# A change to a kernel

A Trainium2 kernel in raw Bass. Each change is traced through the code before it is run; then its result is given, and at the end why.

## The inputs

From the reference program:

~~~python
kernel_name = 'mk_xattn_ffn_d1_seqx_r4_3314e6'
~~~

The reference program's inputs, by name, type and shape:

~~~text
x: float32 [4, 512, 256]
ctx_1024: float32 [4, 1024, 256]
L0_xattn_cos: float32 [1024, 32]
L0_xattn_sin: float32 [1024, 32]
L0_xattn_ln_lat_g: float32 [256]
L0_xattn_ln_lat_b: float32 [256]
L0_xattn_ln_ctx_g: float32 [256]
L0_xattn_ln_ctx_b: float32 [256]
L0_xattn_Wq: float32 [256, 1024]
L0_xattn_Wkv: float32 [256, 2048]
L0_xattn_Wo: float32 [1024, 256]
L0_xattn_bo: float32 [256]
L0_ffn_expert_sel: float32 [16, 256]
L0_ffn_keys: float32 [16, 256, 128]
L0_ffn_values: float32 [16, 128, 256]
~~~

## The kernel

This version passes the check below. Parts that the changes do not touch are left out, as marked.

~~~python
from contextlib import ExitStack
import concourse.bass as bass
from concourse import mybir
F32 = mybir.dt.float32
F32R = mybir.dt.float32r
ALU = mybir.AluOpType
ACT = mybir.ActivationFunctionType
P = 128
DMA = 16
B, NQ, D = 4, 512, 256
S = 1024
HEADS, DH = 16, 64
INNER = HEADS * DH
KT = D // P
PAIRS = HEADS // 2
NPAIR = B * PAIRS
STEPS = 8
ALL = B * NQ
EXPERTS, HID = 16, 128
CHUNKS = ALL // 512
PER = 512 // P
# ... lines 22 to 27 stand in the diff
TILES = B * S // P
EPS = 1e-5
# ... lines 30 to 35 stand in the diff
def wait(eng, sem, value):
    if isinstance(value, int) and value <= 0:
        return
    eng.wait_ge(sem, value)
# ... lines 40 to 43 left out
def shared_state(nc, st):
    def sb(name, shape, dt=F32):
        return st.enter_context(nc.sbuf_tensor(name, shape, dt))
    def sem(name):
        return st.enter_context(nc.semaphore(name))
    sh = Shared()
    sh.yT = sb("yT", [P, 2, ALL])
    sh.ident = sb("ident", [P, P])
    sh.x2_head = sb("x2_head", [P, PER, D])
    sh.xT_hi = sb("xT_hi", [P, 2, KT, NQ], F32R)
    sh.xT_lo = sb("xT_lo", [P, 2, KT, NQ], F32R)
# ... lines 55 to 60 left out
    sh.o_raw = sb("o_raw", [P, NQ])
    sh.den = sb("den", [P, NQ])
# ... lines 63 to 69 left out
    sh.w_raw = sb("w_raw", [P, 4 * D])
    sh.job_ps = [st.enter_context(nc.psum_tensor(f"job_ps{i}", [P, 512], F32)) for i in range(2)]
# ... lines 72 to 96 left out
def product(pe, out, terms, start=True, stop=True):
    for i, (lhsT, rhs) in enumerate(terms):
        mm = pe.matmul(out, lhsT, rhs, start=start and i == 0, stop=stop and i == len(terms) - 1)
    return mm
def project_y(pe, sh, n, mt, bank, w_hi, w_lo, par, at=WO_AT):
# ... lines 102 to 138 left out
def add_y(dve, sh, n, mt, bank, bias=None):
    wait(dve, sh.y_projected, 2 * n + 1 + mt)
    wait(dve, sh.y_added, 2 * n - 1 + mt)
    at = n // PAIRS * NQ
# ... lines 143 to 163 left out
def store_gates(sp, sh, sel_dram, c):
    wait(sp, sh.gate_ready, 2 * c + 2)
# ... lines 166 to 172 stand in the diff
        def sb(name, shape, dt=F32):
            return st.enter_context(nc.sbuf_tensor(name, shape, dt))
        def psum(name, shape):
            return st.enter_context(nc.psum_tensor(name, shape, F32))
        def sem(name):
            return st.enter_context(nc.semaphore(name))
        yT, ident, job_ps, x2_head = sh.yT, sh.ident, sh.job_ps, sh.x2_head
        xT_hi, xT_lo, ctxT_hi, ctxT_lo = sh.xT_hi, sh.xT_lo, sh.wide_hi, sh.wide_lo
        o_raw, den, k32, w_raw = sh.o_raw, sh.den, sh.k32, sh.w_raw
# ... lines 182 to 185 left out
        sin_sb = sb("sin_sb", [P, S])
        col_sb = sb("col_sb", [P, 10])
        ctx_raw = [sb(f"ctx_raw{i}", [P, D]) for i in range(2)]
        x_raw = sb("x_raw", [P, D])
        bn_c = sb("bn_c", [P, 6])
        bn_x = sb("bn_x", [P, 6])
        mv_c = [sb(f"mv_c{i}", [P, 2]) for i in range(2)]
# ... lines 193 to 199 stand in the diff
        ctx_n = sb("ctx_n", [P, D])
# ... lines 201 to 206 stand in the diff
        rstd_h = sb("rstd_h", [P, PER])
        w_hi = [sb("w_hi0", [P, WC], F32R), sh.w_hi1]
        w_lo = [sb("w_lo0", [P, WC], F32R), sh.w_lo1]
        wv_raw = sb("wv_raw", [P, KT * DUO])
        wv_hi = [sb(f"wv_hi{i}", [P, KT * DUO], F32R) for i in range(2)]
# ... lines 212 to 215 left out
        q_hi = [sb(f"q_hi{i}", [P, NQ], F32R) for i in range(2)]
        q_lo = [sb(f"q_lo{i}", [P, NQ], F32R) for i in range(2)]
        sh.o_hi = [sb("o_hi0", [P, NQ], F32R), sh.o_hi1]
        sh.o_lo = [sb("o_lo0", [P, NQ], F32R), sh.o_lo1]
        v_sb = [sb(f"v_sb{i}", [P, STEPS * DUO]) for i in range(2)]
# ... lines 221 to 223 left out
        score_ps = [psum(f"score_ps{i}", [P, 2, NQ]) for i in range(2)]
        o_ps = psum("o_ps", [P, NQ])
        side_ps = psum("side_ps", [P, NQ])
        consts_loaded = sem("consts_loaded")
        ident_zero = sem("ident_zero")
        sin_signed = sem("sin_signed")
        ones_ready = sem("ones_ready")
        cols_loaded = sem("cols_loaded")
# ... lines 232 to 237 stand in the diff
        power_ready = sem("power_ready")
        rstd_ready = sem("rstd_ready")
        normed = sem("normed")
        turned = sem("turned")
        affine_done = sem("affine_done")
        tile_hi = sem("tile_hi")
        tile_split = sem("tile_split")
        w_loaded = sem("w_loaded")
        w_hi_done = sem("w_hi_done")
        w_stored = sem("w_stored")
        w_fetched = sem("w_fetched")
        wv_loaded = sem("wv_loaded")
        wv_hi_done = sem("wv_hi_done")
        wv_split = sem("wv_split")
# ... lines 252 to 254 left out
        k_evac = sem("k_evac")
# ... lines 256 to 263 left out
        q_hi_done = sem("q_hi_done")
        q_split = sem("q_split")
        v_projected = sem("v_projected")
        v_stored = sem("v_stored")
# ... lines 268 to 281 left out
        head_rstd = sem("head_rstd")
# ... lines 283 to 288 left out
        g_lat, b_lat, g_ctx, b_ctx, bo = (col_sb[:, 2 * i:2 * i + 2] for i in range(5))
        def w_part(w, which, k):
            at = (which * KT + k) * P
            return w[:, at:at + P]
# ... lines 293 to 316 stand in the diff
        @block.sync
# ... lines 318 to 327 stand in the diff
                for which, src, off in ((0, Wq, 0), (1, Wkv, 0)):
                    at = which * KT * P
                    sp.dma_start(w_raw[:, at:at + KT * P].rearrange("c (k n) -> c k n", k=KT),
                                 src[:, w * P + off:(w + 1) * P + off].rearrange("(k c) n -> c k n", k=KT)
# ... lines 332 to 334 left out
            def load_v_weights(j):
                wait(sp, wv_split, j)
                sp.dma_start(wv_raw[:].rearrange("c (k n) -> c k n", k=KT),
                             Wkv[:, INNER + j * DUO:INNER + (j + 1) * DUO].rearrange("(k c) n -> c k n", k=KT)
                             ).then_inc(wv_loaded, DMA)
# ... lines 340 to 358 left out
            def swap_half(half):
                sp.wait_ge(k_evac, half + 1)
                for q in range(4):
                    a, b = 32 * q, 32 * (q ^ 1)
                    sp.dma_start(k_half(k_swap, half)[a:a + 32, :], k_half(k32, half)[b:b + 32, :]
                                 ).then_inc(half_swapped[half], DMA)
# ... lines 365 to 369 left out
                    sp.dma_start(k_swap[a:a + 32, :], k32[b:b + 32, :]).then_inc(k_swapped, DMA)
            def load_keys(lot):
# ... lines 372 to 400 stand in the diff
            store_v_pack(1)
            load_v_weights(2)
            def iteration(n):
                p = n + 1
                if p < NPAIR:
                    swap_k(p)
# ... lines 407 to 413 stand in the diff
                if n > 0:
                    turn_den(sp, sh, n - 1)
                if n + 3 < PAIRS:
# ... lines 417 to 454 left out
        def _(pool):
            pool.memset(ident[:], 0.0).then_inc(ident_zero, 1)
            pool.wait_ge(ident_zero, 1)
            pool.affine_select(out=ident[:], in_=ident[:], compare_op=ALU.not_equal, fill=1.0, base=0,
                               pattern=[[-1, P]], channel_multiplier=1).then_inc(ident_ready, 1)
            def rstd(t):
# ... lines 461 to 474 stand in the diff
                pool.tensor_copy(ctx_at(ctxT_hi, t), ctx_t32[:]).then_inc(tile_hi, 1)
                if has_x(t):
                    pool.tensor_copy(x_at(xT_hi, t), x_t32[:]).then_inc(tile_hi, 1)
                pool.wait_ge(tile_hi, blocks(t + 1))
                pool.tensor_tensor(ctx_at(ctxT_lo, t), ctx_t32[:], ctx_at(ctxT_hi, t),
                                   ALU.subtract).then_inc(tile_split, 1)
                if has_x(t):
                    pool.tensor_tensor(x_at(xT_lo, t), x_t32[:], x_at(xT_hi, t), ALU.subtract).then_inc(tile_split, 1)
            def split_weights(w):
                par = w % 2
                pool.wait_ge(w_loaded, 3 * DMA * (w + 1))
# ... lines 486 to 492 stand in the diff
                pool.tensor_tensor(w_lo[par][:], w_raw[:, 0:WC], w_hi[par][:], ALU.subtract).then_inc(w_split, 1)
            def split_v_weights(j):
                par = j % 2
# ... lines 496 to 502 stand in the diff
            def rope_times(p):
                pool.wait_ge(k_swapped, 4 * DMA * p)
                pool.tensor_tensor(k_swap[:], k_swap[:], sin_sb[:], ALU.mult).then_inc(k_times, 1)
            def rope_first(half):
                pool.wait_ge(half_swapped[half], 4 * DMA)
                part = k_half(k_swap, half)
# ... lines 509 to 515 stand in the diff
                    pool.tensor_scalar(x_nh[i], x2_head[:, i, :], mv_h[:, i, 0:1], rstd_h[:, i:i + 1],
                                       ALU.subtract, ALU.mult).then_inc(head_normed, 1)
            def split_keys(lot):
                pool.wait_ge(key_hi_done, lot + 1)
                pool.tensor_tensor(lot_part(ctxT_lo, lot), key_raw[lot][:], lot_part(ctxT_hi, lot),
                                   ALU.subtract).then_inc(sh.key_split, 1)
            for slot in range(2):
                pool.memset(var_sb[slot][:], 1.0).then_inc(power_ready, 1)
# ... lines 524 to 543 stand in the diff
                    rstd(t)
                if p < NPAIR:
                    rope_times(p)
                if n + 2 < PAIRS:
# ... lines 548 to 560 left out
        def _(pe):
            def split_terms(par, which, rhs_hi, rhs_lo):
                terms = []
                for k in range(KT):
                    hi, lo = w_part(w_hi[par], which, k), w_part(w_lo[par], which, k)
                    terms += [(hi, rhs_hi(k)), (hi, rhs_lo(k)), (lo, rhs_hi(k))]
                return terms
            def ctx_cols(t, p, half):
                return lambda k: t[:, p // PAIRS % 2, k, half * 512:(half + 1) * 512]
            def x_cols(t, p):
                return lambda k: t[:, p // PAIRS % 2, k, :]
            def turn_tile(t, bank, c_n, x_rows_):
                for k in range(KT):
                    tr = pe.transpose(bank[:, k * P:(k + 1) * P], c_n[:, k * P:(k + 1) * P], ident[:])
                if has_x(t):
                    for k in range(KT):
                        tr = pe.transpose(bank[:, D + k * P:D + (k + 1) * P], x_rows_[:, k * P:(k + 1) * P], ident[:])
                tr.then_inc(turned, 1)
# ... lines 579 to 583 left out
            def k_product(p, half):
                product(pe, job_ps[half][:], split_terms(p % 2, 1, ctx_cols(ctxT_hi, p, half),
                                                         ctx_cols(ctxT_lo, p, half))).then_inc(k_projected, 1)
# ... lines 587 to 593 stand in the diff
                elif FIRST_TILES + n <= TILES:
                    wait(pe, affine_done, blocks(FIRST_TILES + n))
                elif n in (25, 26):
                    pe.wait_ge(head_added, n - 24)
                elif n in (27, 28):
                    pe.wait_ge(head_split, n - 26)
                elif n == 29:
# ... lines 601 to 607 stand in the diff
                for i in range(2):
                    tile = 2 * j // PAIRS * STEPS + 2 * (f % FILLS) + i
                    terms = []
                    for k in range(KT):
                        c_hi, c_lo = ctx_at(ctxT_hi, tile)[:, k, :], ctx_at(ctxT_lo, tile)[:, k, :]
                        hi, lo = (w[par][:, k * DUO:(k + 1) * DUO] for w in (wv_hi, wv_lo))
                        terms += [(c_hi, hi), (c_hi, lo), (c_lo, hi)]
                    mm = product(pe, bank[:, i * DUO:(i + 1) * DUO], terms)
                mm.then_inc(v_projected, 1)
            def project_v(n, half):
# ... lines 618 to 624 stand in the diff
                        pe.wait_ge(wv_fetched, 2 * DMA * (j - DUOS + 1))
                else:
                    pe.wait_ge(q_split, n + 2)
                v_product(j, FILLS + 2 * n + half)
            def scores(n, s):
                g, par = STEPS * n + s, n % 2
                if s == 0:
# ... lines 632 to 638 stand in the diff
                terms = [(k_hi, q_hi), (k_lo, q_hi), (k_hi, q_lo)]
                for i, (k, q) in enumerate(terms):
                    for h in range(2):
                        rows = slice(DH * h, DH * h + DH)
# ... lines 643 to 656 left out
            def denominators(n, part):
# ... lines 658 to 662 left out
                for e in range(2):
                    for h in range(2):
                        at = DH * h + QUAD * e
# ... lines 666 to 675 stand in the diff
                        tr = pe.transpose(job_ps[1][:, i * D + mt * P:i * D + (mt + 1) * P],
                                          yT[:, mt, (t + i) * P:(t + i + 1) * P], ident[:])
                tr.then_inc(head_turned, 1)
            def head_turn_x(t):
                pe.wait_ge(head_normed, t + 2)
                for k in range(KT):
                    for i in range(2):
                        tr = pe.transpose(job_ps[1][:, (k * 2 + i) * P:(k * 2 + i + 1) * P],
# ... lines 684 to 709 stand in the diff
                for m in range(MACROS):
                    scores(n, 2 * m)
                    scores(n, 2 * m + 1)
# ... lines 713 to 718 stand in the diff
                    if m == 1 and n + 2 < NPAIR:
# ... lines 720 to 761 left out
        def _(act):
            def affine(t, bank, c_to, x_to):
                for k in range(KT):
                    a = act.activation(c_to[:, k, :], bank[:, k * P:(k + 1) * P], ACT.Identity,
                                       bias=b_ctx[:, k:k + 1], scale=g_ctx[:, k:k + 1])
                a.then_inc(affine_done, 1)
                if has_x(t):
                    for k in range(KT):
# ... lines 770 to 784 stand in the diff
                    act.wait_ge(k_split, p + 1)
                act.copy(k_half(k32, half), job_ps[half][:]).then_inc(k_evac, 1)
# ... lines 787 to 798 stand in the diff
                act.copy(k_hi[p % 2][:], k32[:]).then_inc(k_hi_done, 1)
# ... lines 800 to 812 left out
            def round_weights(w):
                act.wait_ge(w_loaded, 3 * DMA * (w + 1))
                act.copy(w_hi[w % 2][:], w_raw[:, 0:WC]).then_inc(w_hi_done, 2)
            def round_v_weights(j):
                act.wait_ge(wv_loaded, DMA * (j + 1))
                act.copy(wv_hi[j % 2][:], wv_raw[:]).then_inc(wv_hi_done, 1)
# ... lines 819 to 850 stand in the diff
                act.copy(xT_hi[:, 0, :, t * P:(t + 2) * P],
                         job_ps[1][:].rearrange("p (k n) -> p k n", k=KT)).then_inc(head_hi, 1)
            def round_keys(lot):
                act.wait_ge(q_projected, 3 * PAIRS if lot < 2 else NPAIR)
                act.wait_ge(keys_loaded, DMA * min(lot + 1, 2) if lot < 2 else 4 * DMA)
                act.copy(lot_part(ctxT_hi, lot), key_raw[lot][:]).then_inc(key_hi_done, 1)
            def iteration(n):
                p, t, j = n + 1, n + FIRST_TILES, n // 2 + 1
# ... lines 859 to 864 stand in the diff
                        if p < NPAIR:
                            evac_k(p, 0)
                            evac_k(p, 1)
                        if n > 0:
                            evac_o(n - 1)
                    if m == 1:
                        if p < NPAIR:
                            round_q(p)
                        if n + 2 < NPAIR:
                            store_v(j, FILLS + 2 * n)
                    if m == 2:
# ... lines 876 to 882 stand in the diff
                            head_round(2 * (n - 26))
                        if n == 28:
                            exp_gate(act, sh, 0, job_ps[1])
# ... lines 886 to 894 left out
            round_o(act, act.copy, sh, NPAIR - 2, 0)
            evac_o(NPAIR - 1)
        @block.vector
# ... lines 898 to 911 stand in the diff
                    dve.bn_stats(bn_x[:], x_rows).then_inc(bn_done, 1)
                dve.wait_ge(bn_done, blocks(t + 1))
                dve.tensor_copy(carry_dve[:], bn_c[:, 0:1])
                dve.bn_aggr(mv_c[slot][:], bn_c[:]).then_inc(aggregated, 1)
                if has_x(t):
                    dve.bn_aggr(mv_x[:], bn_x[:]).then_inc(aggregated, 1)
                dve.wait_ge(aggregated, blocks(t + 1))
                wait(dve, rstd_ready, t - 1)
                dve.tensor_scalar(var_sb[slot][:, 0:1], mv_c[slot][:, 1:2], EPS, None, ALU.add).then_inc(stats_ready, 1)
                if has_x(t):
                    dve.tensor_scalar(var_sb[slot][:, 1:2], mv_x[:, 1:2], 1.0 + EPS, EPS * EPS,
                                      ALU.mult, ALU.add).then_inc(stats_ready, 1)
# ... lines 924 to 938 stand in the diff
            def split_v_weights(j):
                dve.wait_ge(wv_hi_done, j + 1)
                dve.tensor_tensor(wv_lo[j % 2][:], wv_raw[:], wv_hi[j % 2][:], ALU.subtract).then_inc(wv_split, 1)
# ... lines 942 to 948 stand in the diff
                dve.tensor_tensor(k32[:], k32[:], cos_sb[:], ALU.mult).then_inc(k_times, 1)
# ... lines 950 to 955 left out
            def rope_first(half):
                dve.wait_ge(k_evac, half + 1)
                dve.wait_ge(half_swapped[half], 4 * DMA)
                part = k_half(k32, half)
                dve.tensor_tensor(part, part, k_half(cos_sb, half), ALU.mult).then_inc(half_times[half], 1)
                dve.wait_ge(half_times[half], 2)
                dve.tensor_tensor(part, part, k_half(k_swap, half), ALU.add).then_inc(k_roped, 1)
            def split_k_first(half):
                dve.wait_ge(k_hi_done, half + 1)
                dve.tensor_tensor(k_half(k_lo[0], half), k_half(k32, half), k_half(k_hi[0], half),
                                  ALU.subtract).then_inc(k_split, 1)
# ... lines 967 to 971 left out
            def sum_up(n, m):
                dve.wait_ge(clipped, STEPS * n + 2 * m + 2)
                wait(dve, den_ready, 2 * n - 1 + m // 2)
# ... lines 975 to 1002 stand in the diff
            dve.memset(raw(sh.sel_hi), 0.0).then_inc(sel_zero, 1)
# ... lines 1004 to 1035 left out
            def iteration(n):
                p, t = n + 1, n + FIRST_TILES
                for m in range(MACROS):
# ... lines 1039 to 1047 left out
                    if m == 0:
# ... lines 1049 to 1051 left out
                            split_o(dve, sh, n - 2, n % 2)
                        if n == 29:
# ... lines 1054 to 1060 stand in the diff
                        if n >= 2:
                            add_y(dve, sh, n - 2, 0, side_ps, bo)
# ... lines 1063 to 1084 left out
def ffn_phase(nc, sh, x, values, sel_dram, inv_dram, out):
    with ExitStack() as st:
        def sb(name, shape, dt=F32):
            return st.enter_context(nc.sbuf_tensor(name, shape, dt))
        def psum(name, shape):
            return st.enter_context(nc.psum_tensor(name, shape, F32))
        def sem(name):
            return st.enter_context(nc.semaphore(name))
# ... lines 1093 to 1095 left out
        GROUP = 4
        FIRST_SHIFT = 2
        EVAC_AT, LOGITS_AT, TURN_OUT_AT, LAST_Y_AT = FLAG, 9, 12, 14
        yT, ident, turn_ps = sh.yT, sh.ident, sh.job_ps
        xT_hi, xT_lo, key_hi, key_lo = sh.xT_hi, sh.xT_lo, sh.wide_hi, sh.wide_lo
# ... lines 1101 to 1109 left out
        rstd = [sb(f"rstd2{i}", [P, 1]) for i in range(2)]
        power = sb("power2", [P, 1])
# ... lines 1112 to 1135 left out
        rstd_ready = sem("rstd_ready2")
        normed = sem("normed2")
# ... lines 1138 to 1381 left out
            def normalize(t, slot):
                wait(dve, rstd_ready, t + 1)
                wait(dve, x_turned, t - 1)
                row = x2[:, bass.ds(t + PER, 1), :].rearrange("p a d -> p (a d)")
                dve.tensor_scalar(x_n[slot][:], row, mv[slot][:, 0:1], rstd[slot][:],
                                  ALU.subtract, ALU.mult).then_inc(normed, 1)
# ... lines 1388 to 1464 left out
    cols = np.concatenate([np.asarray(v).reshape(KT, P) for v in vectors], axis=0).T
# ... lines 1466 to 1490 left out
~~~

## The check

Each version is built for the chip and then run in the instruction-level simulator with its race detector on. The run must end, and the outputs must be finite and agree with the reference within bounds. A version can fail by a data race, a semaphore race, a deadlock, NaN or inf, wrong values, a read of memory that it has not written, or a refusal by the build. The simulator fills memory that was never written with NaN and refuses most reads of bytes that still belong to an earlier tile.

## Change 1, to the kernel above

~~~diff
--- before.py
+++ after.py
@@ -22,6 +22,7 @@
 WC = 2 * KT * P + D
 WO_AT = 2 * KT * P
 WO_LAG = 3
+LATE_X = 11
 DUO = 2 * P
 DUOS = PAIRS // 2
 FILLS = 4
@@ -30,6 +31,7 @@
 CLIP_HI = 59874.141715197816
 CLIP_LO = 1.670170079024566e-05
 FIRST_TILES = 10
+FIRST_DUOS = FIRST_TILES // 2
 MACROS = STEPS // 2
 QUAD = 32
 RING = 4
@@ -166,7 +168,8 @@
     dst = sel_dram[bass.ds(c, 1), :, :].rearrange("a e n -> (a e) n")
     sp.dma_start(dst, sh.gate[:]).then_inc(sh.gate_stored, DMA)
 def blocks(t):
-    return t + (t + 1) // 2
+    u = t - FIRST_TILES
+    return u + (u + 1) // 2 + (1 if t > LATE_X else 0)
 def attention_phase(nc, sh, x, ctx_in, cosT, sinT, cols, Wq, Wkv, Wo, selT, keys, values, sel_dram, packs, v_packs,
                     inv_dram):
     with ExitStack() as st:
@@ -193,7 +196,7 @@
         mv_x = sb("mv_x", [P, 2])
         var_sb = [sb(f"var_sb{i}", [P, 2]) for i in range(2)]
         rstd_sb = [sb(f"rstd_sb{i}", [P, 2]) for i in range(2)]
-        power = sb("power", [P, 2])
+        power = sb("power", [P, 4])
         carry_pool = sb("carry_pool", [P, 2])
         carry_dve = sb("carry_dve", [P, 1])
         carry_act = sb("carry_act", [P, 1])
@@ -201,6 +204,10 @@
         x_n = sb("x_n", [P, D])
         ctx_t32 = sb("ctx_t32", [P, KT, P])
         x_t32 = sb("x_t32", [P, KT, P])
+        first_bn = [sb(f"first_bn{i}", [P, 4, 6]) for i in range(2)]
+        first_mv = [sb(f"first_mv{i}", [P, 4, 2]) for i in range(2)]
+        first_var = [sb(f"first_var{i}", [P, 4]) for i in range(2)]
+        first_rstd = [sb(f"first_rstd{i}", [P, 4]) for i in range(2)]
         bn_h = sb("bn_h", [P, PER, 6])
         mv_h = sb("mv_h", [P, PER, 2])
         var_h = sb("var_h", [P, PER])
@@ -232,6 +239,15 @@
         rows_loaded = [sem(f"rows_loaded{i}") for i in range(3)]
         ctx_loaded = [sem(f"ctx_loaded{i}") for i in range(2)]
         x_loaded = sem("x_loaded")
+        first_bn_done = sem("first_bn_done")
+        first_aggregated = sem("first_aggregated")
+        first_stats = sem("first_stats")
+        first_rstd_ready = sem("first_rstd_ready")
+        first_normed = sem("first_normed")
+        first_turned = sem("first_turned")
+        first_affine = sem("first_affine")
+        first_hi = sem("first_hi")
+        first_split = sem("first_split")
         bn_done = sem("bn_done")
         stats_ready = sem("stats_ready")
         aggregated = sem("aggregated")
@@ -293,24 +309,37 @@
         x_nh = [ctx_n[:], ctx_raw[0][:], ctx_raw[1][:], ctx_t32[:].rearrange("p k n -> p (k n)")]
         rows_c = [p_[:].rearrange("p j (i d) -> p (j i) d", d=D) for p_ in probs[:2]]
         rows_x = p_sum[0][:].rearrange("p j (i d) -> p (j i) d", d=D)
-        first_cn = [x2_head[:, i, :] for i in range(2)]
-        first_xn = [den[:, i * D:(i + 1) * D] for i in range(2)]
-        first_ct = [x2_head[:, 2 + i, :].rearrange("p (k n) -> p k n", k=KT) for i in range(2)]
-        first_xt = [o_raw[:, i * D:(i + 1) * D].rearrange("p (k n) -> p k n", k=KT) for i in range(2)]
+        first_cn = [x2_head[:, 2 * i:2 * i + 2, :] for i in range(2)]
+        first_xn = [t[:].rearrange("p (i d) -> p i d", d=D) for t in (den, o_raw)]
+        first_ct = [yT[:, 0, i * NQ:(i + 1) * NQ].rearrange("p (k n) -> p k n", k=KT) for i in range(2)]
+        first_xt = [yT[:, 1, i * NQ:(i + 1) * NQ].rearrange("p (k n) -> p k n", k=KT) for i in range(2)]
         key_raw = [w_raw, w_raw, k_swap, cos_sb]
         def lot_part(t, lot):
             return t[:, lot // 2, lot % 2, :]
         def ctx_at(t, tile):
             return t[:, tile // STEPS % 2, :, tile % STEPS * P:(tile % STEPS + 1) * P]
+        def x_index(tile):
+            return STEPS // 2 if tile == LATE_X else tile // 2
         def x_at(t, tile):
-            i = tile % STEPS // 2
-            return t[:, tile // STEPS % 2, :, i * P:(i + 1) * P]
+            i = x_index(tile)
+            return t[:, i // PER % 2, :, i % PER * P:(i % PER + 1) * P]
         def has_x(tile):
-            return tile % 2 == 0
+            return tile % 2 == 0 or tile == LATE_X
+        def duo_x(d):
+            return d < PER // 2
+        def duo_cols(t, d):
+            at = 2 * d % STEPS * P
+            return t[:, 2 * d // STEPS % 2, :, at:at + DUO]
+        def duo_banks(d):
+            if d < 2:
+                return score_ps[d][:, 0, :], score_ps[d][:, 1, :]
+            return (o_ps if d == 2 else side_ps)[:], None
         def fill_bank(f):
+            if f < 2:
+                return score_ps[1][:, f, :]
             if f < FILLS:
-                return (o_ps, side_ps)[f % 2]
-            return job_ps[1 - f % 2]
+                return (o_ps, side_ps)[f % 2][:]
+            return job_ps[1 - f % 2][:]
         def k_half(t, half):
             return t[:, half * 512:(half + 1) * 512]
         block = st.enter_context(nc.Block())
@@ -318,10 +347,11 @@
         def _(sp):
             def load_tile(t):
                 if t >= FIRST_TILES:
-                    sp.wait_ge(normed, blocks(t - 1))
+                    sp.wait_ge(first_normed, FIRST_DUOS)
+                    wait(sp, normed, blocks(t if t in (LATE_X, LATE_X + 1) else t - 1))
                 sp.dma_start(ctx_raw[t % 2][:], ctx_in[t * P:(t + 1) * P, :]).then_inc(ctx_loaded[t % 2], DMA)
-                if has_x(t):
-                    i = t // 2
+                if t >= FIRST_TILES and has_x(t):
+                    i = x_index(t)
                     sp.dma_start(x_raw[:], x[i * P:(i + 1) * P, :]).then_inc(x_loaded, DMA)
             def load_weights(w):
                 wait(sp, w_split, w)
@@ -372,29 +402,30 @@
                 k, e = lot // 2, 8 * (lot % 2)
                 sp.dma_start(key_raw[lot][:].rearrange("p (e h) -> p e h", h=HID),
                              keys[e:e + 8, k * P:(k + 1) * P, :].rearrange("e d h -> d e h")).then_inc(keys_loaded, DMA)
-            sp.dma_start(rows_c[0][:, 0, :], ctx_in[0:P, :]).then_inc(rows_loaded[0], DMA)
-            sp.dma_start(rows_x[:, 0, :], x[0:P, :]).then_inc(rows_loaded[0], DMA)
-            sp.dma_start(col_sb[:], cols).then_inc(cols_loaded, DMA)
-            sp.dma_start(rows_c[0][:, 1:4, :], ctx_in[P:4 * P, :].rearrange("(t p) d -> p t d", p=P)
-                         ).then_inc(rows_loaded[1], DMA)
-            sp.dma_start(rows_x[:, 1:4, :], x[P:4 * P, :].rearrange("(t p) d -> p t d", p=P)
-                         ).then_inc(rows_loaded[1], DMA)
+            for i in range(2):
+                two = slice(2 * i, 2 * i + 2)
+                sp.dma_start(rows_c[0][:, two, :], ctx_in[2 * i * P:(2 * i + 2) * P, :].rearrange("(t p) d -> p t d", p=P)
+                             ).then_inc(rows_loaded[i], DMA)
+                sp.dma_start(rows_x[:, two, :], x[2 * i * P:(2 * i + 2) * P, :].rearrange("(t p) d -> p t d", p=P)
+                             ).then_inc(rows_loaded[i], DMA)
+                if i == 0:
+                    sp.dma_start(col_sb[:], cols).then_inc(cols_loaded, DMA)
             load_weights(0)
-            load_v_weights(0)
             sp.dma_start(rows_c[1], ctx_in[4 * P:8 * P, :].rearrange("(t p) d -> p t d", p=P)
                          ).then_inc(rows_loaded[2], DMA)
+            load_v_weights(0)
             for q in range(4):
                 rows = slice(32 * q, 32 * q + 32)
                 sp.dma_start(cos_sb[rows, :], cosT).then_inc(consts_loaded, DMA)
                 sp.dma_start(sin_sb[rows, :], sinT).then_inc(consts_loaded, DMA)
             load_tile(8)
             load_tile(9)
+            swap_half(0)
             load_weights(1)
             load_v_weights(1)
-            swap_half(0)
-            swap_half(1)
             store_pack(0)
             store_v_pack(0)
+            swap_half(1)
             load_tile(FIRST_TILES)
             load_weights(2)
             store_pack(1)
@@ -407,7 +438,7 @@
                 if n + FIRST_TILES + 1 < TILES:
                     load_tile(n + FIRST_TILES + 1)
                 if n == 1:
-                    sp.wait_ge(tile_split, blocks(FIRST_TILES))
+                    sp.wait_ge(first_turned, FIRST_DUOS)
                     sp.dma_start(x2_head[:], x[0:512, :].rearrange("(t p) d -> p t d", p=P)).then_inc(head_loaded, DMA)
                     for k in range(KT):
                         sp.dma_start(sh.sel_w[:, k, :], selT[k * P:(k + 1) * P, :]).then_inc(head_loaded, DMA)
@@ -461,14 +492,20 @@
                 slot = t % 2
                 pool.wait_ge(stats_ready, blocks(t + 1))
                 wait(pool, normed, blocks(t - 1))
-                pool.tensor_tensor(rstd_sb[slot][:], var_sb[slot][:], power[:], ALU.pow).then_inc(rstd_ready, 1)
-            def split_first(t):
-                pool.wait_ge(tile_hi, blocks(t + 1))
-                pool.tensor_tensor(ctx_at(ctxT_lo, t), first_ct[t % 2], ctx_at(ctxT_hi, t),
-                                   ALU.subtract).then_inc(tile_split, 1)
-                if has_x(t):
-                    pool.tensor_tensor(x_at(xT_lo, t), first_xt[t // 2 % 2], x_at(xT_hi, t),
-                                       ALU.subtract).then_inc(tile_split, 1)
+                pool.tensor_tensor(rstd_sb[slot][:], var_sb[slot][:], power[:, 0:2], ALU.pow).then_inc(rstd_ready, 1)
+            def rstd_first(d):
+                pool.wait_ge(first_stats, d + 1)
+                wait(pool, first_normed, d - 1)
+                w = 4 if duo_x(d) else 2
+                pool.tensor_tensor(first_rstd[d % 2][:, 0:w], first_var[d % 2][:, 0:w], power[:, 0:w],
+                                   ALU.pow).then_inc(first_rstd_ready, 1)
+            def split_first(d):
+                pool.wait_ge(first_hi, d + 1)
+                last = pool.tensor_tensor(duo_cols(ctxT_lo, d), first_ct[d % 2], duo_cols(ctxT_hi, d), ALU.subtract)
+                if duo_x(d):
+                    last = pool.tensor_tensor(xT_lo[:, 0, :, d * DUO:(d + 1) * DUO], first_xt[d % 2],
+                                            xT_hi[:, 0, :, d * DUO:(d + 1) * DUO], ALU.subtract)
+                last.then_inc(first_split, 1)
             def split_tile(t):
                 pool.wait_ge(affine_done, blocks(t + 1))
                 wait(pool, q_projected, PAIRS * (t // STEPS - 1))
@@ -486,7 +523,7 @@
                 pool.wait_ge(q_projected, w - 1)
                 wait(pool, y_projected, 2 * (w - WO_LAG - 1))
                 pool.wait_ge(w_stored, 2 * DMA * (w - 1))
-                pool.tensor_tensor(carry_pool[:], power[:], power[:], ALU.add)
+                pool.tensor_tensor(carry_pool[:], power[:, 0:2], power[:, 0:2], ALU.add)
                 pool.tensor_copy(w_hi[par][:, 0:WC // 2], w_raw[:, 0:WC // 2]).then_inc(w_hi_done, 1)
                 pool.tensor_copy(w_hi[par][:, WC // 2:], w_raw[:, WC // 2:WC]).then_inc(w_hi_done, 1)
                 pool.wait_ge(w_hi_done, 2 * (w + 1))
@@ -496,7 +533,7 @@
                 pool.wait_ge(wv_loaded, DMA * (j + 1))
                 pool.wait_ge(v_projected, FILLS * (j - 1))
                 pool.wait_ge(wv_stored, 2 * DMA * (j - 1))
-                pool.tensor_tensor(carry_pool[:], power[:], power[:], ALU.add)
+                pool.tensor_tensor(carry_pool[:], power[:, 0:2], power[:, 0:2], ALU.add)
                 pool.tensor_copy(wv_hi[par][:], wv_raw[:]).then_inc(wv_hi_done, 1)
                 pool.wait_ge(wv_hi_done, j + 1)
                 pool.tensor_tensor(wv_lo[par][:], wv_raw[:], wv_hi[par][:], ALU.subtract).then_inc(wv_split, 1)
@@ -509,7 +546,7 @@
                 pool.tensor_tensor(part, part, k_half(sin_sb, half), ALU.mult).then_inc(half_times[half], 1)
             def head_norm(t):
                 pool.wait_ge(head_stats, t + 2)
-                pool.tensor_tensor(rstd_h[:, t:t + 2], var_h[:, t:t + 2], power[:], ALU.pow).then_inc(head_rstd, 1)
+                pool.tensor_tensor(rstd_h[:, t:t + 2], var_h[:, t:t + 2], power[:, 0:2], ALU.pow).then_inc(head_rstd, 1)
                 pool.wait_ge(head_rstd, t // 2 + 1)
                 pool.wait_ge(tile_split, blocks(TILES))
                 for i in (t, t + 1):
@@ -524,20 +561,19 @@
             pool.memset(power[:], -0.5).then_inc(power_ready, 1)
             pool.wait_ge(power_ready, 3)
             pool.memset(ones[:], 1.0).then_inc(ones_ready, 1)
-            for t in range(STEPS):
-                rstd(t)
-                if t >= 2:
-                    split_first(t - 2)
-                if t == 6:
-                    pool.wait_ge(sin_signed, 2)
-                    rope_first(0)
-            split_first(STEPS - 2)
-            rstd(STEPS)
-            split_first(STEPS - 1)
-            rstd(STEPS + 1)
+            rstd_first(0)
+            rstd_first(1)
+            split_first(0)
+            rstd_first(2)
+            split_first(1)
+            rstd_first(3)
+            split_first(2)
+            split_first(3)
+            pool.wait_ge(sin_signed, 2)
+            rope_first(0)
+            rstd_first(4)
             rope_first(1)
-            split_first(STEPS)
-            split_first(STEPS + 1)
+            split_first(4)
             def iteration(n):
                 t, p = n + FIRST_TILES, n + 1
                 if t < TILES:
@@ -587,7 +623,9 @@
             def project_k(p, half):
                 n = p - 1
                 if half == 0:
-                    pe.wait_ge(tile_split, blocks(STEPS * (p // PAIRS + 1)))
+                    pe.wait_ge(first_split, FIRST_DUOS if p >= PAIRS else STEPS // 2)
+                    if p >= PAIRS:
+                        pe.wait_ge(tile_split, blocks(STEPS * (p // PAIRS + 1)))
                     pack_ready(p)
                     if p // 2 <= DUOS * B - 1:
                         pe.wait_ge(v_stored, min(FILLS + 2 * n, FILLS * NPAIR // 2))
@@ -601,7 +639,7 @@
                     pe.wait_ge(sh.gate_exp, 1)
                 k_product(p, half)
             def q_product(p):
-                product(pe, job_ps[0][:], split_terms(p % 2, 0, x_cols(xT_hi, p), x_cols(xT_lo, p))
+                product(pe, job_ps[1 if p == 0 else 0][:], split_terms(p % 2, 0, x_cols(xT_hi, p), x_cols(xT_lo, p))
                         ).then_inc(q_projected, 1)
             def v_product(j, f):
                 par, bank = j % 2, fill_bank(f)
@@ -618,7 +656,9 @@
                 j = n // 2 + 1
                 if half == 0:
                     pe.wait_ge(k_evac, 2 * n + 4)
-                    pe.wait_ge(tile_split, blocks(STEPS * (2 * j // PAIRS + 1)))
+                    if j >= DUOS:
+                        pe.wait_ge(first_split, FIRST_DUOS)
+                        pe.wait_ge(tile_split, blocks(STEPS * (2 * j // PAIRS + 1)))
                     if j < DUOS:
                         pe.wait_ge(wv_split, j + 1)
                     else:
@@ -632,7 +672,7 @@
                     pe.wait_ge(k_split, n + 2 if n > 0 else 1)
                     pe.wait_ge(q_split, n + 1)
                 if n == 0 and s == 1:
-                    pe.wait_ge(affine_done, blocks(FIRST_TILES))
+                    pe.wait_ge(v_stored, 2)
                 if n == 0 and s == STEPS // 2:
                     pe.wait_ge(k_split, 2)
                 wait(pe, exp_done, g - 1)
@@ -666,10 +706,16 @@
                         mm = pe.matmul(side_ps[at:at + QUAD, :], ones[:], p_sum[2 * part + e][:, h, :],
                                        start=(part == 0), stop=(part == 1))
                 mm.then_inc(den_ready, 1)
-            def turn_first(t):
-                pe.wait_ge(normed, blocks(t + 1))
-                wait(pe, affine_done, blocks(t - 1))
-                turn_tile(t, score_ps[t // STEPS][:, t % 2, :], first_cn[t % 2], first_xn[t // 2 % 2])
+            def turn_first(d):
+                pe.wait_ge(first_normed, d + 1)
+                c_bank, x_bank = duo_banks(d)
+                for bank, rows in ((c_bank, first_cn[d % 2]), (x_bank, first_xn[d % 2])):
+                    if bank is not None:
+                        for k in range(KT):
+                            for i in range(2):
+                                tr = pe.transpose(bank[:, (2 * k + i) * P:(2 * k + i + 1) * P],
+                                                  rows[:, i, k * P:(k + 1) * P], ident[:])
+                tr.then_inc(first_turned, 1)
             def head_turn_y(t):
                 for i in range(2):
                     for mt in range(2):
@@ -684,26 +730,24 @@
                                           x_nh[t + i][:, k * P:(k + 1) * P], ident[:])
                 tr.then_inc(head_x_turned, 1)
             pe.wait_ge(ident_ready, 1)
-            for t in range(5):
-                turn_first(t)
-            pe.wait_ge(tile_split, blocks(4))
+            turn_first(0)
+            turn_first(1)
+            turn_first(2)
+            pe.wait_ge(first_split, 1)
+            pe.wait_ge(wv_split, 1)
+            pe.wait_ge(first_affine, 2)
+            v_product(0, 0)
+            pe.wait_ge(first_split, 2)
             pe.wait_ge(w_split, 1)
             k_product(0, 0)
-            turn_first(5)
-            pe.wait_ge(wv_split, 1)
-            v_product(0, 0)
-            turn_first(6)
+            q_product(0)
+            turn_first(3)
             v_product(0, 1)
-            turn_first(7)
-            pe.wait_ge(tile_split, blocks(8))
+            pe.wait_ge(first_split, 4)
+            pe.wait_ge(q_split, 1)
             k_product(0, 1)
-            pe.wait_ge(k_evac, 1)
-            q_product(0)
-            turn_first(STEPS)
-            pe.wait_ge(v_stored, 1)
             v_product(0, 2)
-            turn_first(STEPS + 1)
-            pe.wait_ge(v_stored, 2)
+            pe.wait_ge(first_affine, 4)
             v_product(0, 3)
             def iteration(n):
                 p, t = n + 1, n + FIRST_TILES
@@ -713,6 +757,9 @@
                     if m == 0 and p < NPAIR:
                         project_k(p, 0)
                         project_k(p, 1)
+                    if n == 0 and m == 1:
+                        pe.wait_ge(v_stored, FILLS)
+                        turn_first(FIRST_DUOS - 1)
                     if m == 1 and p < NPAIR:
                         pe.wait_ge(k_evac, 2 * p + 1)
                         q_product(p)
@@ -770,15 +817,23 @@
                         a = act.activation(x_to[:, k, :], bank[:, D + k * P:D + (k + 1) * P], ACT.Identity,
                                            bias=b_lat[:, k:k + 1], scale=g_lat[:, k:k + 1])
                     a.then_inc(affine_done, 1)
-            def affine_first(t):
-                act.wait_ge(turned, t + 1)
-                wait(act, tile_split, blocks(t - 1))
-                c_to, x_to = first_ct[t % 2], first_xt[t // 2 % 2]
-                affine(t, score_ps[t // STEPS][:, t % 2, :], c_to, x_to)
-                act.wait_ge(affine_done, blocks(t + 1))
-                act.copy(ctx_at(ctxT_hi, t), c_to).then_inc(tile_hi, 1)
-                if has_x(t):
-                    act.copy(x_at(xT_hi, t), x_to).then_inc(tile_hi, 1)
+            def affine_first(d):
+                act.wait_ge(first_turned, d + 1)
+                wait(act, first_split, d - 1)
+                c_bank, x_bank = duo_banks(d)
+                for k in range(KT):
+                    last = act.activation(first_ct[d % 2][:, k, :], c_bank[:, k * DUO:(k + 1) * DUO], ACT.Identity,
+                                          bias=b_ctx[:, k:k + 1], scale=g_ctx[:, k:k + 1])
+                if duo_x(d):
+                    for k in range(KT):
+                        last = act.activation(first_xt[d % 2][:, k, :], x_bank[:, k * DUO:(k + 1) * DUO], ACT.Identity,
+                                              bias=b_lat[:, k:k + 1], scale=g_lat[:, k:k + 1])
+                last.then_inc(first_affine, 1)
+                act.wait_ge(first_affine, d + 1)
+                last = act.copy(duo_cols(ctxT_hi, d), first_ct[d % 2])
+                if duo_x(d):
+                    last = act.copy(xT_hi[:, 0, :, d * DUO:(d + 1) * DUO], first_xt[d % 2])
+                last.then_inc(first_hi, 1)
             def evac_k(p, half):
                 act.wait_ge(k_projected, 2 * p + 1 + half)
                 if p > 0:
@@ -787,12 +842,12 @@
             def round_q(p):
                 act.wait_ge(q_projected, p + 1)
                 wait(act, scores_ready, STEPS * (p - 1))
-                act.copy(q_hi[p % 2][:], job_ps[0][:]).then_inc(q_hi_done, 1)
+                act.copy(q_hi[p % 2][:], job_ps[1 if p == 0 else 0][:]).then_inc(q_hi_done, 1)
             def store_v(j, f):
                 act.wait_ge(v_projected, f + 1)
                 wait(act, pv_done, STEPS * 2 * (j - 1))
                 at = f % FILLS * 512
-                act.copy(v_sb[j % 2][:, at:at + 512], fill_bank(f)[:]).then_inc(v_stored, 1)
+                act.copy(v_sb[j % 2][:, at:at + 512], fill_bank(f)).then_inc(v_stored, 1)
             def round_k(p):
                 act.wait_ge(k_roped, p + 2)
                 wait(act, scores_ready, STEPS * (p - 1))
@@ -819,32 +874,22 @@
             act.wait_ge(power_ready, 3)
             act.activation(carry_act[:], power[:, 0:1], ACT.Exp)
             act.wait_ge(cols_loaded, DMA)
-            affine_first(0)
-            affine_first(1)
-            round_weights(0)
-            affine_first(2)
-            affine_first(3)
-            round_v_weights(0)
-            affine_first(4)
-            evac_k(0, 0)
-            affine_first(5)
-            store_v(0, 0)
             def round_k_first(half):
                 act.wait_ge(k_roped, half + 1)
                 act.copy(k_half(k_hi[0], half), k_half(k32, half)).then_inc(k_hi_done, 1)
-            affine_first(6)
+            affine_first(0)
+            affine_first(1)
+            affine_first(2)
+            store_v(0, 0)
+            evac_k(0, 0)
+            round_q(0)
+            affine_first(3)
             store_v(0, 1)
+            evac_k(0, 1)
             round_k_first(0)
-            affine_first(7)
-            evac_k(0, 1)
-            round_q(0)
-            affine_first(STEPS)
             store_v(0, 2)
+            store_v(0, 3)
             round_weights(1)
-            store_v(0, 3)
-            affine_first(STEPS + 1)
-            round_k_first(1)
-            round_v_weights(1)
             def head_round(t):
                 act.wait_ge(q_projected, 3 * PAIRS)
                 act.wait_ge(head_x_turned, t // 2 + 1)
@@ -859,6 +904,11 @@
                 for m in range(MACROS):
                     exp(n, 2 * m)
                     exp(n, 2 * m + 1)
+                    if n == 0 and m == 0:
+                        round_v_weights(1)
+                        round_k_first(1)
+                    if n == 0 and m == 1:
+                        affine_first(FIRST_DUOS - 1)
                     if m == 0:
                         if n >= 2:
                             round_o(act, act.copy, sh, n - 2, n % 2)
@@ -876,7 +926,7 @@
                         if p < NPAIR:
                             round_k(p)
                         if t < TILES:
-                            act.wait_ge(turned, t + 1)
+                            act.wait_ge(turned, t - FIRST_TILES + 1)
                             wait(act, tile_split, blocks(t))
                             affine(t, job_ps[1], ctx_t32, x_t32)
                         if n in (26, 27):
@@ -898,14 +948,10 @@
         def _(dve):
             def stats(t):
                 slot = t % 2
-                if t < STEPS:
-                    dve.wait_ge(rows_loaded[0 if t == 0 else 1 if t < 4 else 2], DMA if t >= 4 else 2 * DMA)
-                    c_rows, x_rows = rows_c[t // 4][:, t % 4, :], rows_x[:, t // 2, :]
-                else:
-                    dve.wait_ge(ctx_loaded[slot], DMA * ((t - STEPS) // 2 + 1))
-                    if has_x(t):
-                        dve.wait_ge(x_loaded, DMA * ((t - STEPS) // 2 + 1))
-                    c_rows, x_rows = ctx_raw[slot][:], x_raw[:]
+                dve.wait_ge(ctx_loaded[slot], DMA * ((t - STEPS) // 2 + 1))
+                if has_x(t):
+                    dve.wait_ge(x_loaded, DMA * (blocks(t) - (t - FIRST_TILES) + 1))
+                c_rows, x_rows = ctx_raw[slot][:], x_raw[:]
                 wait(dve, aggregated, blocks(t))
                 dve.bn_stats(bn_c[:], c_rows).then_inc(bn_done, 1)
                 if has_x(t):
@@ -924,15 +970,63 @@
             def normalize(t, c_to, x_to):
                 dve.wait_ge(rstd_ready, t + 1)
                 slot = t % 2
-                if t < STEPS:
-                    c_rows, x_rows = rows_c[t // 4][:, t % 4, :], rows_x[:, t // 2, :]
-                else:
-                    c_rows, x_rows = ctx_raw[slot][:], x_raw[:]
+                c_rows, x_rows = ctx_raw[slot][:], x_raw[:]
                 dve.tensor_scalar(c_to, c_rows, mv_c[slot][:, 0:1], rstd_sb[slot][:, 0:1],
                                   ALU.subtract, ALU.mult).then_inc(normed, 1)
                 if has_x(t):
                     dve.tensor_scalar(x_to, x_rows, mv_x[:, 0:1], rstd_sb[slot][:, 1:2],
                                       ALU.subtract, ALU.mult).then_inc(normed, 1)
+            def duo_rows(d):
+                if d < FIRST_DUOS - 1:
+                    return [rows_c[d // 2][:, 2 * d % 4 + i, :] for i in range(2)]
+                return [t[:] for t in ctx_raw]
+            def stats_first(d):
+                slot, width = d % 2, 4 if duo_x(d) else 2
+                if d < 2:
+                    dve.wait_ge(rows_loaded[d], 2 * DMA)
+                elif d < FIRST_DUOS - 1:
+                    dve.wait_ge(rows_loaded[2], DMA)
+                else:
+                    for i in range(2):
+                        dve.wait_ge(ctx_loaded[i], DMA)
+                rows = duo_rows(d)
+                if duo_x(d):
+                    rows = rows + [rows_x[:, 2 * d + i, :] for i in range(2)]
+                for i in range(width):
+                    last = dve.bn_stats(first_bn[slot][:, i, :], rows[i])
+                last.then_inc(first_bn_done, 1)
+                dve.wait_ge(first_bn_done, d + 1)
+                for i in range(width):
+                    last = dve.bn_aggr(first_mv[slot][:, i, :], first_bn[slot][:, i, :])
+                last.then_inc(first_aggregated, 1)
+                dve.wait_ge(first_aggregated, d + 1)
+                wait(dve, first_rstd_ready, d - 1)
+                last = dve.tensor_scalar(first_var[slot][:, 0:2], first_mv[slot][:, 0:2, 1], EPS, None, ALU.add)
+                if duo_x(d):
+                    last = dve.tensor_scalar(first_var[slot][:, 2:4], first_mv[slot][:, 2:4, 1], 1.0 + EPS, EPS * EPS,
+                                             ALU.mult, ALU.add)
+                last.then_inc(first_stats, 1)
+            def normalize_first(d):
+                slot = d % 2
+                dve.wait_ge(first_rstd_ready, d + 1)
+                wait(dve, first_turned, d - 1)
+                for i, rows in enumerate(duo_rows(d)):
+                    last = dve.tensor_scalar(first_cn[slot][:, i, :], rows, first_mv[slot][:, i, 0:1],
+                                             first_rstd[slot][:, i:i + 1], ALU.subtract, ALU.mult)
+                if duo_x(d):
+                    for i in range(2):
+                        last = dve.tensor_scalar(first_xn[slot][:, i, :], rows_x[:, 2 * d + i, :],
+                                                 first_mv[slot][:, 2 + i, 0:1], first_rstd[slot][:, 2 + i:3 + i],
+                                                 ALU.subtract, ALU.mult)
+                last.then_inc(first_normed, 1)
+            def round_weights():
+                dve.wait_ge(w_loaded, 3 * DMA)
+                dve.tensor_copy(w_hi[0][:], w_raw[:, 0:WC]).then_inc(w_hi_done, 2)
+                split_weights(0)
+            def round_v_weights():
+                dve.wait_ge(wv_loaded, DMA)
+                dve.tensor_copy(wv_hi[0][:], wv_raw[:]).then_inc(wv_hi_done, 1)
+                split_v_weights(0)
             def split_weights(w):
                 dve.wait_ge(w_hi_done, 2 * (w + 1))
                 dve.tensor_tensor(w_lo[w % 2][:], w_raw[:, 0:WC], w_hi[w % 2][:], ALU.subtract).then_inc(w_split, 1)
@@ -942,7 +1036,7 @@
             def split_q(p):
                 dve.wait_ge(q_hi_done, p + 1)
                 wait(dve, scores_ready, STEPS * (p - 1))
-                dve.tensor_tensor(q_lo[p % 2][:], job_ps[0][:], q_hi[p % 2][:], ALU.subtract).then_inc(q_split, 1)
+                dve.tensor_tensor(q_lo[p % 2][:], job_ps[1 if p == 0 else 0][:], q_hi[p % 2][:], ALU.subtract).then_inc(q_split, 1)
             def rope_times(p):
                 dve.wait_ge(k_evac, 2 * p + 2)
                 dve.wait_ge(k_swapped, 4 * DMA * p)
@@ -975,28 +1069,26 @@
                 first, second = (probs[(2 * m + j) % RING][:] for j in range(2))
                 dve.tensor_tensor(p_sum[m][:], first, second, ALU.add).then_inc(summed_up, 1)
             dve.wait_ge(power_ready, 3)
-            stats(0)
-            for t in range(FIRST_TILES):
-                if t + 1 < FIRST_TILES:
-                    stats(t + 1)
-                wait(dve, turned, t - 1)
-                normalize(t, first_cn[t % 2], first_xn[t // 2 % 2])
-                if t == 2:
-                    split_weights(0)
-                if t == 4:
-                    split_v_weights(0)
-                if t == 5:
-                    dve.wait_ge(consts_loaded, 8 * DMA)
-                    for q in (0, 2):
-                        rows = slice(32 * q, 32 * q + 32)
-                        dve.tensor_scalar(sin_sb[rows, :], sin_sb[rows, :], -1.0, None, ALU.mult).then_inc(sin_signed, 1)
-                if t == 6:
-                    rope_first(0)
-                if t == 7:
-                    split_k_first(0)
-                if t == 8:
-                    split_q(0)
-                    rope_first(1)
+            stats_first(0)
+            normalize_first(0)
+            stats_first(1)
+            normalize_first(1)
+            stats_first(2)
+            round_weights()
+            normalize_first(2)
+            stats_first(3)
+            round_v_weights()
+            normalize_first(3)
+            dve.wait_ge(consts_loaded, 8 * DMA)
+            for q in (0, 2):
+                rows = slice(32 * q, 32 * q + 32)
+                dve.tensor_scalar(sin_sb[rows, :], sin_sb[rows, :], -1.0, None, ALU.mult).then_inc(sin_signed, 1)
+            split_q(0)
+            stats_first(4)
+            rope_first(0)
+            split_k_first(0)
+            normalize_first(4)
+            rope_first(1)
             split_weights(1)
             split_k_first(1)
             split_v_weights(1)
@@ -1054,7 +1146,7 @@
                             invert_gate(dve, sh, 0, 0)
                     if m == 1:
                         if t < TILES:
-                            dve.wait_ge(turned, t)
+                            wait(dve, turned, t - FIRST_TILES)
                             normalize(t, ctx_n[:], x_n[:])
                         if n > 0:
                             invert_den(dve, sh, n - 1)
~~~

### Trace

1. The hunks, in order:
   - Constants LATE_X and FIRST_DUOS. `blocks` is rebased to count from tile 10.
   - `power` widens to 4 columns. New SBUF tensors `first_bn`, `first_mv`, `first_var`, `first_rstd`. Nine new `first_*` semaphores.
   - `first_cn`/`first_xn`/`first_ct`/`first_xt` become two-tile views on `x2_head`, `den`, `o_raw`, `yT`. `x_index`, `duo_cols`, `duo_banks` and `fill_bank` are added or changed.
   - SP: `load_tile` waits, `rows_loaded` regrouped, load order, `head_loaded` guard.
   - Pool: `rstd` slices `power`; `rstd_first`, `split_first`; carry slices; new prologue.
   - PE: waits in `project_k`, `project_v`, `scores`; `q_product(0)` in `job_ps[1]`; `turn_first`; new prologue; duo 4 turned in iteration 0.
   - ACT: `affine_first(d)`, `round_q`, `store_v`, prologue, and the `turned` wait rebased.
   - DVE: `stats` loses its first-tile branch; `stats_first`, `normalize_first`, `round_weights`, `round_v_weights`; prologue; the `turned` wait rebased.

2. `blocks`: blocks(10)=0, blocks(11)=1+1=2, blocks(12)=2+1+1=4, blocks(13)=3+2+1=6. Tiles 10, 11 and 12 each have an x part, so two increments per tile fit. blocks(16)=6+3+1=10: c increments 6, x tiles 10, 11, 12, 14 give 4, total 10. The `x_loaded` multiples are 1 for t=10 and 2-1+1=2 for t=11. These agree.

3. Space and operands. Per partition the new tensors hold 2*(96+32+16+16)+8 = 328 bytes, which is small. `first_mv[slot][:, 0:2, 1]` is a strided SBUF read on VectorE, and `pow` on Pool reads only SBUF. `power[:]` is still filled by one memset. Legal.

4. DVE first duos: does `first_bn` or `first_mv` of slot 0 get overwritten too early? `first_var[0]` at d=2 waits `first_rstd_ready` >= 1. On Pool, `rstd_first(2)` waits `first_normed` >= 1 before rewriting `first_rstd[0]`. `first_cn[0]` at d=2 waits `first_turned` >= 1. Those three are closed; `first_bn` and `first_mv` rest on DVE's own waits for `first_aggregated` and `first_bn_done`.

5. PE prologue banks. Duo 0 uses the two banks of `score_ps[0]`, duo 1 those of `score_ps[1]`, duo 2 `o_ps`, duo 3 `side_ps`. `v_product(0, 0)` writes `score_ps[1][:, 0, :]` after `first_affine` >= 2, so ACT has finished reading it. It needs tiles 0 and 1, covered by `first_split` >= 1. `k_product(0, 0)` and `q_product(0)` need tiles 0..3 and x rows 0..511, covered by `first_split` >= 2. `k_product(0, 1)` rewrites `job_ps[1]` after `q_split` >= 1, which follows the ACT copy and the DVE subtract. Fill 2 in `o_ps` follows `first_split` >= 4; fill 3 in `side_ps` follows `first_affine` >= 4. Ordered.

6. Does the prologue block anywhere? ACT's `affine_first(2)` waits `first_split` >= 1, and Pool's `split_first(0)` needs only `first_hi` 1. DVE runs `round_weights` before `normalize_first(2)`, which gates the turn of duo 2, and needs only the load. `store_v(0, 0)` then needs `wv_split`, given by DVE after `stats_first(3)`, which itself needs `first_rstd_ready` 2. DVE's `split_q(0)` needs ACT's `round_q(0)`, which needs PE's `q_product(0)` before duo 3. Nothing circular shows. `scores(0, 1)` now waits `v_stored` >= 2, which drains both halves of `score_ps[1]`.

7. Rebased semaphores for tiles 10 and up. `stats_ready`, `normed`, `affine_done`, `tile_hi`, `tile_split`, `bn_done` and `aggregated` go through `blocks`, so they start at 0. `turned` had its waits changed to `t - FIRST_TILES + 1` on ACT and `t - FIRST_TILES` on DVE. What of `rstd_ready`? It is incremented in `rstd(t)` by `.then_inc(rstd_ready, 1)`, once per tile. Formerly Pool's prologue called `rstd(t)` for t = 0..9, giving 10 before iteration 0. The new prologue calls `rstd_first(0)` to `rstd_first(4)`, which increment `first_rstd_ready` instead. Thus `rstd_ready` is 0 when iteration 0 starts.

8. The waits on it: `stats(t)` keeps the unchanged line `wait(dve, rstd_ready, t - 1)`, and `normalize(t)` keeps `dve.wait_ge(rstd_ready, t + 1)`. For t = 10 these ask for 9 and 11. Pool's `rstd(10)` begins with `pool.wait_ge(stats_ready, blocks(t + 1))`, that is `stats_ready` >= 2. Those two increments are issued by DVE only after the wait for 9. DVE waits for Pool and Pool waits for DVE.

9. Could another increment supply the count? The total over t = 10..31 is 22, but none arrives before `stats(10)`. The ffn phase has its own `rstd_ready2`. The call of `stats(10)` lies in left-out lines of DVE's iteration, but `normalize(t, ctx_n[:], x_n[:])` under `if m == 1` with t = 10 is printed, and it alone demands 11. At most one `rstd` call per iteration is printed, and `rstd(10)` gives only 1. Even if the statistics ran one tile ahead, the count stays far under 11.

10. Downstream: with DVE stopped in iteration 0, neither `normed` for tile 10 nor the later `p_sum` work comes, so PE, ACT and SP run out of satisfied waits.

11. Remaining place: `turn_first(4)` puts duo 4 in `side_ps`, and `affine_first(4)` reads it there on ACT, while `denominators(0, 0)` also writes `side_ps`. The waits in `denominators` are partly left out, so this cannot be settled. It depends on `summed_up` from DVE, which may already be stopped by then. This is only a possible fault.

12. Weighing: the prologue traces as ordered. The tile pipeline from tile 10 waits on absolute counts of `rstd_ready` that lost their ten earlier increments, and this is met on every schedule in iteration 0. The forecast is a hang there, ahead of the uncertain `side_ps` question.

Verdict before the run: it deadlocks (chance of passing: 3 in 100).

### Result

The version deadlocked.

~~~text
DeadlockException: Deadlock detected!
simulate(): machine quiescent with 20 timeline(s) still parked — deadlock:
  core 0 I-117: parked on SemWait { wait: SyncWait { sync_type: semaphore, id: 149, ant_name: Some("normed"), wait_mode: sem_ge_imm, wait_value: Some(2), wait_reg: None }, receive_overhead_ns: 0 }
  core 0 I-1501: parked on SemWait { wait: SyncWait { sync_type: semaphore, id: 149, ant_name: Some("normed"), wait_mode: sem_ge_imm, wait_value: Some(2), wait_reg: None }, receive_overhead_ns: 12 }
  core 0 I-6643: parked on SemWait { wait: SyncWait { sync_type: semaphore, id: 171, ant_name: Some("k_roped"), wait_mode: sem_ge_imm, wait_value: Some(3), wait_reg: None }, receive_overhead_ns: 8 }
  core 0 I-8718: parked on SemWait { wait: SyncWait { sync_type: semaphore, id: 148, ant_name: Some("rstd_ready"), wait_mode: sem_ge_imm, wait_value: Some(9), wait_reg: None }, receive_overhead_ns: 7 }
[cut]
~~~

## Trying a fix

Steps 7 to 9 found it. I-8718 is parked on `rstd_ready` at 9, the `t - 1` of `stats(10)`; the waits for `normed` at 2 and `k_roped` at 3 follow from it, and the rest is cut. Both DVE waits need counts from `FIRST_TILES`.

~~~diff
--- before.py
+++ after.py
@@ -963,5 +963,5 @@
                     dve.bn_aggr(mv_x[:], bn_x[:]).then_inc(aggregated, 1)
                 dve.wait_ge(aggregated, blocks(t + 1))
-                wait(dve, rstd_ready, t - 1)
+                wait(dve, rstd_ready, t - FIRST_TILES - 1)
                 dve.tensor_scalar(var_sb[slot][:, 0:1], mv_c[slot][:, 1:2], EPS, None, ALU.add).then_inc(stats_ready, 1)
                 if has_x(t):
@@ -969,5 +969,5 @@
                                       ALU.mult, ALU.add).then_inc(stats_ready, 1)
             def normalize(t, c_to, x_to):
-                dve.wait_ge(rstd_ready, t + 1)
+                dve.wait_ge(rstd_ready, t - FIRST_TILES + 1)
                 slot = t % 2
                 c_rows, x_rows = ctx_raw[slot][:], x_raw[:]
~~~

For tile 10 the waits become -1, which `wait` skips, and 1, which `rstd(10)` supplies. Tile 12 waits for 1 before it rewrites `var_sb[0]`, so the slot stays guarded. No space or increment changes. The hang may have hidden the `side_ps` question of step 11: `denominators(0, 0)` against the read in `affine_first(4)`, whose order rests partly on left-out lines. Another stale count in a left-out line is possible. A pass is likely. Chance of passing: 85 in 100.

The patched version passed the check.

The patched version passed, not run on a chip. The patch cures the fault: both waits again count tiles from 10, and the guard on `var_sb` stays. Nothing of the change or of its overlap is given up. No run tested either hunk alone. The pass shows no second stale count and no checker fault at `side_ps`, which the forecast had left open because it rested partly on left-out lines.

## Why change 1 failed

The deciding rule, that a wait needs increments that add up to its value, comes from the code and the message. Before the change, Pool's ten prologue calls of `rstd(t)` supplied the count that both absolute waits assumed. A chip (not run) would hang too: the Trainium skill's page on debugging hangs lists an unsatisfiable set of semaphore waits among the usual causes.

The trace in hindsight. The forecast was right, and steps 7 and 8 decided it. Step 9 rested partly on left-out lines for the call of `stats(10)`; I-8718 confirms that the call comes before the wait for 11. Step 10 also holds, with SP on `normed` and DVE's missing work felt elsewhere. The doubt of step 11 over duo 4 in `side_ps` rested on left-out waits in `denominators`. The patched version has the same lines there and passed, so the checker finds no fault in them; the chip is not run.

To carry over. When a prologue moves its first trips to new semaphores, list every wait left on each old semaphore and check that its value is rebased by the increments that went away, one semaphore at a time.
